# WKV cross-attention, Hadamard-transformed FFN and top-two mixture-of-experts over 2048 tokens

A Trainium2 kernel in Tile, and a series of changes to it. Each change is traced through the code, then its result is given.

The kernel takes 2048 tokens in eight steps of 256 and keeps activations feature-major in `v4` tiles; each step runs layer norm, a scan-based `wkv`, and a gated FFN whose second weight is first put through a 2048-point Hadamard transform (`fwht_kj`, `fwht_i`, with the DRAM tile `turned` between them). Generators interleave the vector, scalar and GpSimd work of neighbouring steps with the matmuls of the current FFN. `dispatch` writes the tokens to `out`, picks two experts per token, and scatters normalised rows with four metadata columns into the DRAM tile `queue`, where each expert owns 2048 rows. The expert phase reads the first `CAP` = 640 rows of each expert's segment, runs that expert's FFN and adds the weighted result into `out` by indirect DMA; longer queues go through `longer`. Semaphores and slots come from the dependencies tracked by `tile.TileContext`.

## The inputs

The reference program's inputs, by name, type and shape:

~~~text
x: float32 [8, 256, 512]
ctx_2048: float32 [8, 256, 512]
g_xattn: float32 [2]
g_ffn: float32 [2]
L0_xattn_w: float32 [512]
L0_xattn_u: float32 [512]
L0_ffn_W1: float32 [2048, 512]
L0_ffn_W2: float32 [512, 2048]
L0_ffn_W3: float32 [2048, 512]
L1_xattn_time_decay: float32 [512]
L1_xattn_time_first: float32 [512]
L1_ffn_gate_w: float32 [8, 512]
L1_ffn_w1: float32 [8, 1024, 512]
L1_ffn_w2: float32 [8, 512, 1024]
L1_ffn_w3: float32 [8, 1024, 512]
~~~

## The kernel

This version passes the check below.

~~~python
from contextlib import ExitStack
import concourse.bass as bass
import concourse.tile as tile
from concourse import mybir
from concourse._compat import with_exitstack
from concourse.masks import make_identity
FP = mybir.dt.float32
U32 = mybir.dt.uint32
I32 = mybir.dt.int32
AF = mybir.ActivationFunctionType
ALU = mybir.AluOpType
AX = mybir.AxisListType
PSUM = bass.MemoryType.PSUM
DRAM = bass.MemoryType.DRAM
P = 128
T = 256
NS = 8
NT = NS * T
NB = T // P
D = 512
DC = D // P
TG = 512
NG = 4
H0 = 2048
HH = 1024
KC = HH // P
NE = 8
EPS = 1e-5
NEG = -1e38
JITTER2 = 0.02
PARTS = ((0, 256), (256, 384))
CAP = 640
ROW = D + 4
NOBODY = 60000.0
@with_exitstack
def flamingo_kernel(
    ctx: ExitStack,
    tc: tile.TileContext,
    xT: bass.AP,
    ctxT: bass.AP,
    g_xattn: bass.AP,
    g_ffn: bass.AP,
    w0: bass.AP,
    u0: bass.AP,
    W1T: bass.AP,
    W2T: bass.AP,
    W3T: bass.AP,
    td1: bass.AP,
    tf1: bass.AP,
    gateT: bass.AP,
    w1T: bass.AP,
    w2T: bass.AP,
    w3T: bass.AP,
    had: bass.AP,
    out: bass.AP,
):
    nc = tc.nc
    const = ctx.enter_context(tc.tile_pool(name="const", bufs=1))
    wts = ctx.enter_context(tc.tile_pool(name="wts", bufs=2))
    work = ctx.enter_context(tc.tile_pool(name="work", bufs=2))
    small = ctx.enter_context(tc.tile_pool(name="small", bufs=2))
    dram = ctx.enter_context(tc.tile_pool(name="dram", bufs=1, space=DRAM))
    ps_gl = ctx.enter_context(tc.tile_pool(name="ps_gl", bufs=3, space=PSUM))
    ps_o = ctx.enter_context(tc.tile_pool(name="ps_o", bufs=3, space=PSUM))
    ps_st = ctx.enter_context(tc.tile_pool(name="ps_st", bufs=2, space=PSUM))
    def v4(name):
        return work.tile([P, DC, T], FP, tag="v4", name=name, bufs=11)
    def u2(shape, name):
        return work.tile(shape, FP, tag="u2", name=name, bufs=16)
    def h1(width, name):
        return work.tile([P, width], FP, tag="h1", name=name, bufs=18)
    def flat(ap):
        return ap.rearrange("p a t -> p (a t)")
    queue = dram.tile([NE * NT, ROW], FP, name="queue")
    x_in = xT.rearrange("(c p) t -> p c t", p=P)
    ctx_in = ctxT.rearrange("(c p) t -> p c t", p=P)
    x = {}
    def load_x(s):
        x[s] = v4(f"x{s}")
        nc.sync.dma_start(out=x[s], in_=x_in[:, :, s * T : (s + 1) * T])
    def load_ctx(l, s):
        t = v4(f"c{l}_{s}")
        nc.sync.dma_start(out=t, in_=ctx_in[:, :, s * T : (s + 1) * T])
        return t
    def load_w13(src1, src3, name):
        a = wts.tile([P, DC, HH], FP, tag="w1", name=f"w1_{name}")
        b = wts.tile([P, DC, HH], FP, tag="w3", name=f"w3_{name}")
        nc.sync.dma_start(out=a, in_=src1.rearrange("(c p) h -> p c h", p=P))
        nc.sync.dma_start(out=b, in_=src3.rearrange("(c p) h -> p c h", p=P))
        return a, b
    def load_w2(src, name):
        a = wts.tile([P, KC, D], FP, tag="w2", name=f"w2_{name}")
        nc.sync.dma_start(out=a, in_=src.rearrange("(k p) d -> p k d", p=P))
        return a
    def load_const(src, shape, name):
        t = const.tile(shape, FP, tag=name, name=name)
        nc.scalar.dma_start(out=t, in_=src)
        return t
    load_x(0)
    first_ctx = load_ctx(0, 0)
    w2h = [wts.tile([P, KC, D], FP, tag="w2", name=f"w2_{n}") for n in "ab"]
    turned = dram.tile([H0, D], FP, name="turned")
    def by_kj(ap, i):
        return ap.rearrange("(k j i) d -> i k j d", j=8, i=16)[i]
    for i in range(16):
        nc.sync.dma_start(out=w2h[i // KC][:, i % KC, :], in_=by_kj(W2T, i))
    wcol = [load_const(w0, [P, DC], "w0c"), load_const(td1, [P, DC], "w1c")]
    ucol = [load_const(u0, [P, DC], "u0c"), load_const(tf1, [P, DC], "u1c")]
    tgx = load_const(g_xattn.partition_broadcast(P), [P, 2], "tgx")
    tgf = load_const(g_ffn.partition_broadcast(P), [P, 2], "tgf")
    hadm = load_const(had, [P, P], "hadm")
    gate = load_const(gateT, [P, DC, NE], "gate")
    w13 = [load_w13(W1T[:, :HH], W3T[:, :HH], "a")]
    def constant(shape, name, dt=FP):
        return const.tile(shape, dt, tag=name, name=name)
    mean_m = constant([P, P], "mean_m")
    nc.vector.memset(mean_m, 1.0 / D)
    ones = constant([P, P], "ones")
    nc.vector.memset(ones, 1.0)
    mhalf = constant([P, 1], "mhalf")
    nc.vector.memset(mhalf, -0.5)
    ident = constant([P, P], "ident")
    make_identity(nc, ident)
    before = constant([P, P], "before")
    nc.gpsimd.affine_select(
        out=before, in_=ones, compare_op=ALU.is_gt, fill=0.0, base=0,
        pattern=[[1, P]], channel_multiplier=-1,
    )
    rank = constant([P, NE], "rank")
    home = constant([P, NE], "home")
    for e in range(NE):
        nc.vector.memset(rank[:, e : e + 1], float(NE - e))
        nc.vector.memset(home[:, e : e + 1], float(e * NT))
    token_i = constant([P, NT // P], "token_i", I32)
    nc.gpsimd.iota(token_i, pattern=[[P, NT // P]], base=0, channel_multiplier=1)
    token = constant([P, NT // P], "token")
    nc.vector.tensor_copy(token, token_i)
    taken = constant([P, NB, NE], "taken")
    nc.vector.memset(taken, 0.0)
    empty = constant([P, 1, ROW], "empty")
    nc.gpsimd.memset(empty[:, :, :D], 0.0)
    nc.gpsimd.memset(empty[:, :, D:], NOBODY)
    def clear_queues():
        for e in range(NE):
            nc.sync.dma_start(
                out=queue[e * NT : e * NT + CAP, :].rearrange("(b p) d -> p b d", p=P),
                in_=empty.to_broadcast([P, CAP // P, ROW]),
            )
            yield
    had16 = constant([P, P], "had16")
    nc.vector.tensor_tensor(had16, hadm, hadm[:, 112:113].to_broadcast([P, P]), ALU.mult)
    for base, sign in ((0, 1), (15, -1)):
        nc.gpsimd.affine_select(
            out=had16, in_=had16, compare_op=ALU.is_ge, fill=0.0, base=base,
            pattern=[[-16 * sign, 8], [0, 16]], channel_multiplier=sign,
        )
    nc.scalar.activation(tgx, tgx, AF.Tanh)
    nc.scalar.activation(tgf, tgf, AF.Tanh)
    tgf_half = constant([P, 1], "tgf_half")
    nc.vector.tensor_scalar(tgf_half, tgf[:, 1:2], 0.5, None, ALU.mult)
    nc.scalar.activation(wcol[1], wcol[1], AF.Exp)
    nc.vector.tensor_scalar(wcol[1], wcol[1], -1.0, None, ALU.mult)
    ncol = []
    for i in range(2):
        t = constant([P, DC], f"n{i}c")
        nc.vector.tensor_scalar(t, ucol[i], -1.0, None, ALU.mult)
        ncol.append(t)
    def layernorm(src, dst, name):
        s2 = u2([P, 2, T], f"s2_{name}")
        s1 = h1(T, f"s1_{name}")
        nc.gpsimd.tensor_tensor(s2, src[:, 0:2, :], src[:, 2:4, :], ALU.add)
        nc.gpsimd.tensor_tensor(s1, s2[:, 0, :], s2[:, 1, :], ALU.add)
        yield
        mean = ps_st.tile([P, 1, T], FP, tag="st", name=f"mean_{name}")
        nc.tensor.matmul(mean[:, 0, :], lhsT=mean_m, rhs=s1, start=True, stop=True)
        nc.vector.tensor_tensor(dst, src, mean.to_broadcast([P, DC, T]), ALU.subtract)
        yield
        sq = v4(f"sq_{name}")
        nc.scalar.activation(sq, dst, AF.Square)
        q2 = u2([P, 2, T], f"q2_{name}")
        q1 = h1(T, f"q1_{name}")
        nc.gpsimd.tensor_tensor(q2, sq[:, 0:2, :], sq[:, 2:4, :], ALU.add)
        nc.gpsimd.tensor_tensor(q1, q2[:, 0, :], q2[:, 1, :], ALU.add)
        yield
        var = ps_st.tile([P, NB], FP, tag="st", name=f"var_{name}")
        for b in range(NB):
            nc.tensor.matmul(
                var[:, b : b + 1], lhsT=q1[:, b * P : (b + 1) * P], rhs=mean_m[:, 0:1], start=True, stop=True
            )
        rs = small.tile([P, NB], FP, tag="rs", name=f"rs_{name}", bufs=4)
        nc.vector.tensor_scalar(rs, var, EPS, None, ALU.add)
        nc.gpsimd.tensor_tensor(rs, rs, mhalf.to_broadcast([P, NB]), ALU.pow)
        yield
        rstd = ps_st.tile([P, 1, T], FP, tag="st", name=f"rstd_{name}")
        for b in range(NB):
            nc.tensor.transpose(rstd[:, 0, b * P : (b + 1) * P], rs[:, b : b + 1].to_broadcast([P, P]), ident)
        nc.vector.tensor_tensor(dst, dst, rstd.to_broadcast([P, DC, T]), ALU.mult)
        yield
    def wkv(l, s, cx=None):
        if cx is None:
            cx = load_ctx(l, s)
        k = v4(f"k{l}_{s}")
        yield from layernorm(x[s], k, f"k{l}_{s}")
        for hf in range(2):
            cs = slice(2 * hf, 2 * hf + 2)
            kk, vv, xx = k[:, cs, :], cx[:, cs, :], x[s][:, cs, :]
            o = u2([P, 2, T + 1], f"o_{l}_{s}_{hf}")
            p, q = (u2([P, 2 * T + 1], f"{n}_{l}_{s}_{hf}") for n in "pq")
            a2, e2, ev, dd, aa, ee = (
                u2([P, 2, T], f"{n}_{l}_{s}_{hf}") for n in ("a2", "e2", "ev", "dd", "aa", "ee")
            )
            nc.gpsimd.memset(o[:, :, 0:1], NEG)
            nc.gpsimd.memset(p[:, 0:1], 0.0)
            nc.gpsimd.memset(q[:, 0:1], 0.0)
            for j in range(2):
                c = 2 * hf + j
                nc.vector.tensor_tensor_scan(
                    o[:, j, 1:], wcol[l][:, c : c + 1].to_broadcast([P, T]), kk[:, j, :], NEG, ALU.add, ALU.max
                )
            old, new = o[:, :, :T], o[:, :, 1:]
            nc.vector.tensor_tensor(a2, old, new, ALU.subtract)
            nc.vector.tensor_tensor(e2, kk, new, ALU.subtract)
            nc.vector.tensor_tensor(dd, kk, old, ALU.subtract)
            yield
            for j in range(2):
                c = 2 * hf + j
                nc.scalar.activation(a2[:, j, :], a2[:, j, :], AF.Exp, bias=wcol[l][:, c : c + 1])
            nc.scalar.activation(e2, e2, AF.Exp)
            nc.gpsimd.tensor_tensor(ev, e2, vv, ALU.mult)
            for j in range(2):
                c = 2 * hf + j
                nc.scalar.activation(aa[:, j, :], dd[:, j, :], AF.Relu, bias=ucol[l][:, c : c + 1])
                nc.scalar.activation(ee[:, j, :], dd[:, j, :], AF.Relu, scale=-1.0, bias=ncol[l][:, c : c + 1])
            nc.scalar.activation(aa, aa, AF.Exp, scale=-1.0)
            nc.scalar.activation(ee, ee, AF.Exp, scale=-1.0)
            yield
            nc.vector.tensor_tensor_scan(q[:, 1:], flat(a2), flat(e2), 0.0, ALU.mult, ALU.add)
            nc.vector.tensor_tensor_scan(p[:, 1:], flat(a2), flat(ev), 0.0, ALU.mult, ALU.add)
            nc.gpsimd.tensor_tensor(ev, ee, vv, ALU.mult)
            yield
            nc.vector.tensor_tensor(flat(e2), q[:, : 2 * T], flat(aa), ALU.mult)
            nc.vector.tensor_tensor(e2, e2, ee, ALU.add)
            nc.gpsimd.tensor_tensor(flat(a2), p[:, : 2 * T], flat(aa), ALU.mult)
            nc.gpsimd.tensor_tensor(a2, a2, ev, ALU.add)
            nc.vector.reciprocal(e2, e2)
            yield
            nc.vector.tensor_tensor(a2, a2, e2, ALU.mult)
            nc.vector.scalar_tensor_tensor(xx, a2, tgx[:, l : l + 1], xx, ALU.mult, ALU.add)
            yield
    def transform(mat, i, scale):
        w = w2h[i // KC][:, i % KC, :]
        ps = ps_o.tile([P, D], FP, tag="o", name=f"fw_{i}")
        nc.tensor.matmul(ps, lhsT=mat, rhs=w, start=True, stop=True)
        nc.scalar.activation(w, ps, AF.Copy, scale=scale)
    def fwht_kj():
        for i in range(16):
            transform(hadm, i, 1.0)
            if i % 4 == 3:
                lo = i - 3
                for m in range(lo, i + 1):
                    nc.sync.dma_start(out=by_kj(turned, m), in_=w2h[m // KC][:, m % KC, :])
            yield
    def fwht_i():
        for h in range(2):
            nc.sync.dma_start(
                out=w2h[h], in_=turned[h * HH : (h + 1) * HH, :].rearrange("(k p) d -> p k d", p=P)
            )
        yield
        for k in range(16):
            transform(had16, k, 0.5 / H0 ** 0.5)
            yield
    def dispatch(s):
        for b in range(NB):
            tp = ps_st.tile([P, D], FP, tag="st", name=f"xt_{s}_{b}")
            for c in range(DC):
                nc.tensor.transpose(tp[:, c * P : (c + 1) * P], x[s][:, c, b * P : (b + 1) * P], ident)
            xt = u2([P, D], f"xr_{s}_{b}")
            nc.scalar.copy(xt, tp)
            r0 = (s * NB + b) * P
            nc.sync.dma_start(out=out[r0 : r0 + P, :], in_=xt)
            yield
        m = v4(f"m_{s}")
        yield from layernorm(x[s], m, f"m_{s}")
        lg_ps = ps_st.tile([P, NB, NE], FP, tag="st", name=f"lg_{s}")
        for b in range(NB):
            for c in range(DC):
                nc.tensor.matmul(
                    lg_ps[:, b, :],
                    lhsT=m[:, c, b * P : (b + 1) * P],
                    rhs=gate[:, c, :],
                    start=(c == 0),
                    stop=(c == DC - 1),
                )
        def full(name):
            return small.tile([P, NB, NE], FP, tag=name, name=f"{name}_{s}")
        def col(name):
            return small.tile([P, NB, 1], FP, tag=name, name=f"{name}_{s}")
        def wide(t):
            return t.to_broadcast([P, NB, NE])
        def each(t):
            return t.rearrange("p (o e) -> p o e", o=1).to_broadcast([P, NB, NE])
        lg, ab, fac, df, pos, sel = (full(n) for n in ("lg", "ab", "fac", "df", "pos", "sel"))
        oh = [full("oh0"), full("oh1")]
        mx, sm = col("mx"), col("sm")
        meta = small.tile([P, NB, 4], FP, tag="meta", name=f"meta_{s}")
        nc.vector.tensor_copy(meta[:, :, 0], token[:, s * NB : (s + 1) * NB])
        nc.vector.tensor_copy(lg, lg_ps)
        nc.vector.scalar_tensor_tensor(ab, lg, -1.0, lg, ALU.mult, ALU.max)
        for r in range(2):
            nc.vector.tensor_reduce(mx, lg, AX.X, ALU.max)
            nc.vector.tensor_tensor(pos, lg, wide(mx), ALU.is_equal)
            nc.vector.tensor_tensor(pos, pos, each(rank), ALU.mult)
            nc.vector.tensor_reduce(sm, pos, AX.X, ALU.max)
            if r == 0:
                nc.vector.tensor_copy(meta[:, :, 1:2], sm)
            nc.vector.tensor_tensor(oh[r], each(rank), wide(sm), ALU.is_equal)
            nc.vector.tensor_tensor(fac, ab, wide(mx), ALU.max)
            nc.vector.tensor_tensor(df, wide(mx), lg, ALU.subtract)
            nc.vector.scalar_tensor_tensor(fac, fac, JITTER2, df, ALU.mult, ALU.is_ge)
            nc.scalar.activation(df, df, AF.Exp, scale=-1.0)
            nc.vector.tensor_tensor(df, df, fac, ALU.mult)
            nc.vector.tensor_reduce(sm, df, AX.X, ALU.add)
            nc.vector.reciprocal(sm, sm)
            nc.vector.tensor_scalar(meta[:, :, 2 + r : 3 + r], sm, tgf_half, None, ALU.mult)
            if r == 0:
                nc.vector.scalar_tensor_tensor(lg, oh[0], -1e30, lg, ALU.mult, ALU.add)
            yield
        nc.vector.tensor_tensor(sel, oh[0], oh[1], ALU.add)
        nc.vector.tensor_tensor(taken[:, 1, :], taken[:, 0, :], sel[:, 0, :], ALU.add)
        n_ps = ps_st.tile([P, NB, NE], FP, tag="st", name=f"n_{s}")
        nc.tensor.matmul(n_ps, lhsT=before, rhs=sel, start=True, stop=False)
        nc.tensor.matmul(n_ps, lhsT=ones, rhs=taken, start=False, stop=True)
        nc.vector.tensor_tensor(taken[:, 0, :], taken[:, 1, :], sel[:, 1, :], ALU.add)
        nc.vector.tensor_tensor(pos, n_ps, each(home), ALU.add)
        places = []
        for r in range(2):
            nc.vector.tensor_tensor(oh[r], oh[r], pos, ALU.mult)
            nc.vector.tensor_reduce(sm, oh[r], AX.X, ALU.add)
            pl = small.tile([P, NB], U32, tag=f"pl{r}", name=f"pl{r}_{s}")
            nc.vector.tensor_copy(pl, sm[:, :, 0])
            places.append(pl)
        yield
        for b in range(NB):
            tp = ps_st.tile([P, D], FP, tag="st", name=f"mt_{s}_{b}")
            for c in range(DC):
                nc.tensor.transpose(tp[:, c * P : (c + 1) * P], m[:, c, b * P : (b + 1) * P], ident)
            row = u2([P, ROW], f"row_{s}_{b}")
            nc.scalar.copy(row[:, :D], tp)
            nc.gpsimd.tensor_copy(row[:, D:ROW], meta[:, b, :])
            for r in range(2):
                nc.gpsimd.indirect_dma_start(
                    out=queue[:, :],
                    out_offset=bass.IndirectOffsetOnAxis(ap=places[r][:, b : b + 1], axis=0),
                    in_=row,
                    in_offset=None,
                )
            yield
    def hidden(xn, w1, w3, k, width, name):
        cols = slice(k * P, (k + 1) * P)
        if 2 * width <= 512:
            both = ps_gl.tile([P, 2, width], FP, tag="gl", name=f"gl_{name}")
            gp, lp = both[:, 0, :], both[:, 1, :]
        else:
            gp = ps_gl.tile([P, width], FP, tag="gl", name=f"gp_{name}")
            lp = ps_gl.tile([P, width], FP, tag="gl", name=f"lp_{name}")
        for ps, w in ((gp, w1), (lp, w3)):
            for c in range(DC):
                nc.tensor.matmul(ps, lhsT=w[:, c, cols], rhs=xn(c), start=(c == 0), stop=(c == DC - 1))
        t = h1(width, f"t_{name}")
        nc.scalar.activation(t, gp, AF.Tanh, scale=0.5)
        nc.vector.scalar_tensor_tensor(t, t, 1.0, gp, ALU.add, ALU.mult)
        nc.vector.tensor_tensor(t, t, lp, ALU.mult)
        return t
    def run(bg, n):
        for _ in range(n):
            if next(bg, bg) is bg:
                return
    def chain(*gens):
        for gen in gens:
            yield from gen
    def take(gen):
        for _ in gen:
            pass
    xns = {}
    def ffn_norm(s):
        xns[s] = v4(f"xn_{s}")
        yield from layernorm(x[s], xns[s], f"f_{s}")
    def ffn_hidden(s, bg, n):
        hs = []
        for k in range(2 * KC):
            hs.append(hidden(lambda c: xns[s][:, c, :], *w13[k // KC], k % KC, T, f"f{s}_{k}"))
            run(bg, n)
        return hs
    def ffn_out(s, hs, bg, n):
        for c in range(DC):
            o = ps_o.tile([P, T], FP, tag="o", name=f"o_f{s}_{c}")
            for k in range(2 * KC):
                nc.tensor.matmul(
                    o, lhsT=w2h[k // KC][:, k % KC, c * P : (c + 1) * P], rhs=hs[k],
                    start=(k == 0), stop=(k == 2 * KC - 1),
                )
                if k % 4 == 3:
                    run(bg, n)
            nc.vector.scalar_tensor_tensor(
                x[s][:, c, :], o, tgf[:, 0:1], x[s][:, c, :], ALU.mult, ALU.add
            )
    experts = {}
    def load_expert(e):
        a, b = load_w13(w1T[e], w3T[e], f"e{e}")
        experts[e] = (a, b, load_w2(w2T[e], f"e{e}"))
    def unpack(e, mt, n, name):
        who = small.tile([P, n], U32, tag="who", name=f"who_{name}")
        nc.vector.tensor_copy(who, mt[:, :, 0])
        wt, wb = (small.tile([P, n], FP, tag=t, name=f"{t}_{name}") for t in ("wt", "wb"))
        first = float(NE - e)
        nc.vector.scalar_tensor_tensor(wt, mt[:, :, 1], first, mt[:, :, 2], ALU.is_equal, ALU.mult)
        nc.vector.scalar_tensor_tensor(wb, mt[:, :, 1], first, mt[:, :, 3], ALU.not_equal, ALU.mult)
        nc.vector.tensor_tensor(wt, wt, wb, ALU.add)
        return who, wt
    def turn(r, dsts, name):
        tp = ps_st.tile([P, DC, P], FP, tag="st", name=f"rt_{name}")
        for c in range(DC):
            nc.tensor.transpose(tp[:, c, :], r[:, c * P : (c + 1) * P], ident)
        for dst, cs in dsts:
            nc.scalar.copy(dst, tp[:, cs, :])
    def read_part(e, lo, width, name):
        per = DC if DC * width <= DC * T else 2
        tiles = [v4(f"q_{name}_{i}") for i in range(DC // per)]
        views = [
            t.rearrange("p c t -> p (c t)")[:, : per * width].rearrange("p (c t) -> p c t", c=per)
            for t in tiles
        ]
        for b in range(width // P):
            r0 = e * NT + lo + b * P
            bs = slice(b * P, (b + 1) * P)
            r = u2([P, D], f"r_{name}_{b}")
            nc.sync.dma_start(out=r, in_=queue[r0 : r0 + P, :D])
            turn(r, [(v[:, :, bs], slice(i * per, (i + 1) * per)) for i, v in enumerate(views)], f"{name}_{b}")
            yield
        parts[name] = lambda c: views[c // per][:, c % per, :]
    parts, metas = {}, {}
    def prepare(e):
        n = CAP // P
        mt = small.tile([P, n, 4], FP, tag="mt", name=f"mt_{e}")
        nc.sync.dma_start(
            out=mt, in_=queue[e * NT : e * NT + CAP, D:ROW].rearrange("(b p) d -> p b d", p=P)
        )
        metas[e] = unpack(e, mt, n, f"e{e}")
        yield
        for i, (lo, width) in enumerate(PARTS):
            yield from read_part(e, lo, width, f"{e}_{i}")
    def old_rows(who, b, name):
        g = u2([P, D], f"g_{name}")
        nc.gpsimd.indirect_dma_start(
            out=g, out_offset=None, in_=out[:, :],
            in_offset=bass.IndirectOffsetOnAxis(ap=who[:, b : b + 1], axis=0),
            bounds_check=NT - 1, oob_is_err=False,
        )
        return g
    def new_rows(who, wt, b, g, y):
        nc.vector.scalar_tensor_tensor(g, y, wt[:, b : b + 1], g, ALU.mult, ALU.add)
        nc.gpsimd.indirect_dma_start(
            out=out[:, :],
            out_offset=bass.IndirectOffsetOnAxis(ap=who[:, b : b + 1], axis=0),
            in_=g, in_offset=None, bounds_check=NT - 1, oob_is_err=False,
        )
    def expert_part(e, xq, lo, width, name, bg, n):
        w1, w3, w2 = experts[e]
        who, wt = metas[e]
        blocks = range(lo // P, (lo + width) // P)
        g = {b: old_rows(who, b, f"{name}_{b}") for b in blocks}
        ys = {b: ps_o.tile([P, D], FP, tag="o", name=f"y_{name}_{b}") for b in blocks}
        pending = []
        def add(k, t):
            for b in blocks:
                i = (b - blocks[0]) * P
                nc.tensor.matmul(
                    ys[b], lhsT=t[:, i : i + P], rhs=w2[:, k, :], start=(k == 0), stop=(k == KC - 1)
                )
        for k in range(KC):
            pending.append((k, hidden(xq, w1, w3, k, width, f"{name}_{k}")))
            if k > 0:
                add(*pending.pop(0))
            run(bg, n)
        add(*pending.pop(0))
        for b in blocks:
            new_rows(who, wt, b, g[b], ys[b])
    bg = chain(wkv(0, 0, first_ctx), ffn_norm(0))
    fw = fwht_kj()
    run(bg, 2)
    for _ in fw:
        run(bg, 1)
    fw = fwht_i()
    run(fw, 1)
    load_x(1)
    w13.append(load_w13(W1T[:, HH:], W3T[:, HH:], "b"))
    for _ in bg:
        run(fw, 1)
    take(fw)
    for s in range(NS):
        gens = []
        if s + 1 < NS:
            gens += [wkv(0, s + 1), ffn_norm(s + 1)]
        if s > 0:
            gens += [wkv(1, s - 1), dispatch(s - 1)]
        else:
            gens += [clear_queues()]
        bg = chain(*gens)
        if s + 2 < NS:
            load_x(s + 2)
        hs = ffn_hidden(s, bg, 2)
        ffn_out(s, hs, bg, 2)
        take(bg)
    load_expert(0)
    take(chain(wkv(1, NS - 1), dispatch(NS - 1)))
    n_ps = ps_st.tile([P, NE], FP, tag="st", name="n_all")
    nc.tensor.matmul(n_ps, lhsT=ones, rhs=taken[:, 0, :], start=True, stop=True)
    length = constant([P, NE], "length")
    nc.vector.tensor_copy(length, n_ps)
    more = constant([1, NE + 1], "more")
    over = constant([1, NE], "over")
    nc.vector.memset(more, 0.0)
    for lo in range(CAP, NT, P):
        nc.vector.tensor_scalar(over, length[0:1, :], float(lo), None, ALU.is_gt)
        nc.vector.tensor_tensor(more[:, :NE], more[:, :NE], over, ALU.add)
    nc.vector.tensor_reduce(more[:, NE:], more[:, :NE], AX.X, ALU.add)
    more_i = constant([1, NE + 1], "more_i", I32)
    nc.vector.tensor_copy(more_i, more)
    take(prepare(0))
    for e in range(NE):
        if e + 1 < NE:
            load_expert(e + 1)
        bg = prepare(e + 1) if e + 1 < NE else iter(())
        for i, (lo, width) in enumerate(PARTS):
            expert_part(e, parts[f"{e}_{i}"], lo, width, f"{e}_{i}", bg, 1)
        take(bg)
    at = constant([P, 1], "at")
    def longer(e, n):
        experts[e] = (*load_w13(w1T[e], w3T[e], f"l{e}"), load_w2(w2T[e], f"l{e}"))
        nc.vector.tensor_scalar(at, token[:, 0:1], float(CAP), None, ALU.add)
        with tc.For_i(0, n, 1):
            used, row_f = (small.tile([P, 1], FP, tag=t, name=f"{t}_{e}") for t in ("used", "row_f"))
            row_i = small.tile([P, 1], U32, tag="row_i", name=f"row_i_{e}")
            nc.vector.tensor_scalar(row_f, length[:, e : e + 1], -1.0, None, ALU.add)
            nc.vector.tensor_tensor(used, at, row_f, ALU.is_le)
            nc.vector.tensor_tensor(row_f, at, row_f, ALU.min)
            nc.vector.tensor_scalar(row_f, row_f, float(e * NT), None, ALU.add)
            nc.vector.tensor_copy(row_i, row_f)
            nc.vector.tensor_scalar(at, at, float(P), None, ALU.add)
            r = u2([P, ROW], f"r_l{e}")
            nc.gpsimd.indirect_dma_start(
                out=r, out_offset=None, in_=queue[:, :],
                in_offset=bass.IndirectOffsetOnAxis(ap=row_i[:, 0:1], axis=0),
            )
            mt = small.tile([P, 1, 4], FP, tag="mt", name=f"mt_l{e}")
            nc.vector.tensor_copy(mt[:, 0, :], r[:, D:ROW])
            nc.vector.tensor_scalar(mt[:, 0, 0:1], mt[:, 0, 0:1], -NOBODY, None, ALU.add)
            nc.vector.tensor_tensor(mt[:, 0, 0:1], mt[:, 0, 0:1], used, ALU.mult)
            nc.vector.tensor_scalar(mt[:, 0, 0:1], mt[:, 0, 0:1], NOBODY, None, ALU.add)
            metas[e] = unpack(e, mt, 1, f"l{e}")
            t = v4(f"q_l{e}")
            turn(r, [(t[:, :, :P], slice(0, DC))], f"l{e}")
            expert_part(e, lambda c: t[:, c, :P], 0, P, f"l{e}", iter(()), 0)
    total = nc.values_load(more_i[0:1, NE : NE + 1], min_val=0, max_val=NE * (NT - CAP) // P)
    with tc.If(total > 0):
        for e in range(NE):
            n = nc.values_load(more_i[0:1, e : e + 1], min_val=0, max_val=(NT - CAP) // P)
            with tc.If(n > 0):
                longer(e, n)
def kernel(**inputs):
    import numpy as np
    import concourse.bacc as bacc
    from concourse.bass_utils import run_bass_kernel_spmd
    a = {n: np.asarray(v) for n, v in inputs.items()}
    def cols(v):
        return v.reshape(DC, P).T
    had = np.array([[1.0]], np.float32)
    while had.shape[0] < P:
        had = np.block([[had, had], [had, -had]])
    laid = {
        "xT": a["x"].reshape(-1, D).T,
        "ctxT": a["ctx_2048"].reshape(-1, D).T,
        "g_xattn": a["g_xattn"],
        "g_ffn": a["g_ffn"],
        "w0": cols(a["L0_xattn_w"]),
        "u0": cols(a["L0_xattn_u"]),
        "W1T": a["L0_ffn_W1"].T,
        "W2T": a["L0_ffn_W2"].T,
        "W3T": a["L0_ffn_W3"].T,
        "td1": cols(a["L1_xattn_time_decay"]),
        "tf1": cols(a["L1_xattn_time_first"]),
        "gateT": a["L1_ffn_gate_w"].T.reshape(DC, P, NE).transpose(1, 0, 2),
        "w1T": a["L1_ffn_w1"].transpose(0, 2, 1),
        "w2T": a["L1_ffn_w2"].transpose(0, 2, 1),
        "w3T": a["L1_ffn_w3"].transpose(0, 2, 1),
        "had": had,
    }
    nc = bacc.Bacc("TRN2", target_bir_lowering=False, num_devices=1)
    arrays, args = {}, []
    for name, v in laid.items():
        v = np.ascontiguousarray(v)
        arrays[f"in_{name}"] = v
        args.append(nc.dram_tensor(f"in_{name}", v.shape, mybir.dt.from_np(v.dtype), kind="ExternalInput").ap())
    args.append(nc.dram_tensor("out_0", (NG * TG, D), FP, kind="ExternalOutput").ap())
    with tile.TileContext(nc) as tc:
        flamingo_kernel(tc, *args)
    r = run_bass_kernel_spmd(nc, [arrays], core_ids=[0])
    return r.results[0]["out_0"].reshape(a["x"].shape)
~~~

## The check

Each version is built for the chip and then run in the instruction-level simulator with its race detector on. The run must end, and the outputs must be finite and agree with the reference within bounds. A version can fail by a data race (a PSUM bank conflict among them), a semaphore race, a deadlock, NaN or inf, wrong values, a read of memory that it has not written, or a refusal by the build. The simulator fills memory that was never written with NaN and refuses most reads of bytes that still belong to an earlier tile. Tile gives a tile its slot at its first write; tiles of one tag take their slots in the order in which the code first writes them, while other ready work may be reordered; a deadlock over slots is found when the kernel is built.

## Change 1, to the kernel above

~~~diff
--- before.py
+++ after.py
@@ -110,7 +110,10 @@
     tgf = load_const(g_ffn.partition_broadcast(P), [P, 2], "tgf")
     hadm = load_const(had, [P, P], "hadm")
     gate = load_const(gateT, [P, DC, NE], "gate")
+    w2h = [load_w2(W2T[:HH, :], "a"), load_w2(W2T[HH:, :], "b")]
     w13 = [load_w13(W1T[:, :HH], W3T[:, :HH], "a")]
+    load_x(1)
+    w13.append(load_w13(W1T[:, HH:], W3T[:, HH:], "b"))
     def constant(shape, name, dt=FP):
         return const.tile(shape, dt, tag=name, name=name)
     mean_m = constant([P, P], "mean_m")
~~~

The change adds `load_w2` loads that rebind `w2h` before the `constant` tiles, and adds an earlier `load_x(1)` and second `w13` load, leaving the existing ones in place. Two things are to be checked: whether every `w1` and `w3` tile obtains a slot without waiting on work behind it, and whether the rows in `w2h` are in the order `fwht_kj` and `fwht_i` assume.

The pool `wts` has `bufs=2`, and tags `w1` and `w3` now receive "a", "b" and, after `run(fw, 1)`, "b" again. The third pair needs the slots of "a", which `ffn_hidden` reads through `w13[k // KC]` up to s = 7. That index is only 0 or 1, so no line reads `w13[2]`. The FFN work does not wait for this load, and ready work may pass it. `load_expert(0)` then takes whichever slots come free next. No circle forms.

The nested functions use the rebound `w2h`. `load_w2` puts row 128i + q on partition q of slice i, but `by_kj(turned, m)` stores slice i, partition p as row 16p + i. After `transform(hadm, i, 1.0)`, row 16p + i of `turned` holds the sum over q of had[p, q] times row 128i + q. `had16` then mixes the i. Row 16p + i therefore ends as row 128i + p of the true transform.

The two indices agree only where 15p = 127i, which is rows 0 and 2047. In `ffn_out` the other 2046 hidden units meet another unit's weights, so `out` is finite and wrong.

Verdict: it gives wrong values.

Result: the version gave wrong values.

~~~text
output 0 (8, 256, 512): relative error 7.036e-01 (under 2e-2 is asked for); farthest at (7, 51, 409): -2.6599700450897217 for 4.1864423751831055
~~~

## Change 2, to the kernel above

~~~diff
--- before.py
+++ after.py
@@ -100,10 +100,10 @@
     first_ctx = load_ctx(0, 0)
     w2h = [wts.tile([P, KC, D], FP, tag="w2", name=f"w2_{n}") for n in "ab"]
     turned = dram.tile([H0, D], FP, name="turned")
-    def by_kj(ap, i):
-        return ap.rearrange("(k j i) d -> i k j d", j=8, i=16)[i]
+    def by_jk(ap, i):
+        return ap.rearrange("(k j i) d -> i j k d", j=8, i=16)[i]
     for i in range(16):
-        nc.sync.dma_start(out=w2h[i // KC][:, i % KC, :], in_=by_kj(W2T, i))
+        nc.sync.dma_start(out=w2h[i // KC][:, i % KC, :], in_=by_jk(W2T, i))
     wcol = [load_const(w0, [P, DC], "w0c"), load_const(td1, [P, DC], "w1c")]
     ucol = [load_const(u0, [P, DC], "u0c"), load_const(tf1, [P, DC], "u1c")]
     tgx = load_const(g_xattn.partition_broadcast(P), [P, 2], "tgx")
@@ -146,7 +146,6 @@
                 out=queue[e * NT : e * NT + CAP, :].rearrange("(b p) d -> p b d", p=P),
                 in_=empty.to_broadcast([P, CAP // P, ROW]),
             )
-            yield
     had16 = constant([P, P], "had16")
     nc.vector.tensor_tensor(had16, hadm, hadm[:, 112:113].to_broadcast([P, P]), ALU.mult)
     for base, sign in ((0, 1), (15, -1)):
@@ -252,13 +251,13 @@
         ps = ps_o.tile([P, D], FP, tag="o", name=f"fw_{i}")
         nc.tensor.matmul(ps, lhsT=mat, rhs=w, start=True, stop=True)
         nc.scalar.activation(w, ps, AF.Copy, scale=scale)
-    def fwht_kj():
+    def fwht_jk():
         for i in range(16):
             transform(hadm, i, 1.0)
             if i % 4 == 3:
                 lo = i - 3
                 for m in range(lo, i + 1):
-                    nc.sync.dma_start(out=by_kj(turned, m), in_=w2h[m // KC][:, m % KC, :])
+                    nc.sync.dma_start(out=by_jk(turned, m), in_=w2h[m // KC][:, m % KC, :])
             yield
     def fwht_i():
         for h in range(2):
@@ -486,7 +485,7 @@
         for b in blocks:
             new_rows(who, wt, b, g[b], ys[b])
     bg = chain(wkv(0, 0, first_ctx), ffn_norm(0))
-    fw = fwht_kj()
+    fw = fwht_jk()
     run(bg, 2)
     for _ in fw:
         run(bg, 1)
@@ -497,14 +496,13 @@
     for _ in bg:
         run(fw, 1)
     take(fw)
+    clear_queues()
     for s in range(NS):
         gens = []
         if s + 1 < NS:
             gens += [wkv(0, s + 1), ffn_norm(s + 1)]
         if s > 0:
             gens += [wkv(1, s - 1), dispatch(s - 1)]
-        else:
-            gens += [clear_queues()]
         bg = chain(*gens)
         if s + 2 < NS:
             load_x(s + 2)
~~~

The change replaces `by_kj` with `by_jk`, swapping the `j` and `k` order of each slice, and turns `clear_queues` into a plain function called before the main loop. Two things are to be checked: whether the `hadm` transform commutes with the new row order when loads and `turned` writes both use `by_jk`, and whether all clears of `queue` are ordered before the scatters in `dispatch`.

`by_jk(ap, i)` takes rows 128k + 16j + i and lays them on partition 16j + k, with j in 0..7 and k in 0..15. `had` grows by `np.block([[had, had], [had, -had]])`, so the sign at (p, q) depends only on how many one bits p and q share. That count splits into the j bits plus the k bits, whichever stand higher. `transform(hadm, i, 1.0)` thus performs the same sum over j and k, and the store through `by_jk(turned, m)` returns each partition to row 128k + 16j + i. `turned` is in natural row order, and `fwht_i` finds partition 16j + i, as `had16` needs.

Without a `yield`, `clear_queues()` is an ordinary call. It emits eight DMAs, each covering 640 rows from `e * NT`, and `empty` has both its memsets earlier. The first scatter is in `dispatch(0)`, which enters `gens` at s = 1. Its `out=queue[:, :]` overlaps every clear, so the write-after-write tracking makes it wait for all eight.

Verdict: it passes the check.

Result: the version passed the check.

## Change 3, on top of change 2

~~~diff
--- before.py
+++ after.py
@@ -146,6 +146,7 @@
                 out=queue[e * NT : e * NT + CAP, :].rearrange("(b p) d -> p b d", p=P),
                 in_=empty.to_broadcast([P, CAP // P, ROW]),
             )
+            yield
     had16 = constant([P, P], "had16")
     nc.vector.tensor_tensor(had16, hadm, hadm[:, 112:113].to_broadcast([P, P]), ALU.mult)
     for base, sign in ((0, 1), (15, -1)):
~~~

The change puts a `yield` back into the loop of `clear_queues`, whose call stands as a bare statement before the main loop. Two things are to be checked: whether the DMAs from `empty` into `queue` are issued by that call, and whether every row of `queue` that `prepare` and `read_part` read has been written beforehand.

A function whose body holds a `yield` returns a generator when it is called, and none of its body runs until something iterates it. The statement `clear_queues()` before `for s in range(NS):` stores that generator nowhere, and `gens` holds only `wkv`, `ffn_norm` and `dispatch`. The eight DMAs that copy `empty` into `queue` are therefore never emitted.

The remaining writers of `queue` are the scatters in `dispatch`: 2048 tokens with two rows each, which is 4096 rows. `prepare` reads `queue[e * NT : e * NT + CAP, D:ROW]` for eight experts, which is 8 × 640 = 5120 rows. At least 1024 of those rows were never written. By the mean of 512, some expert has at least 128 unwritten rows in its 640.

The load of `mt` reads the four metadata columns of such rows, ahead of the row loads in `read_part`, and the simulator returns NaN for them. A chip would be harmed too: without `NOBODY` in column `D`, `bounds_check=NT - 1` has no reliable index by which to drop these rows.

Verdict: it produces NaN or inf.

Result: the version produced NaN or inf.

~~~text
NonfiniteError: queue_78 has 1608 nan elements, 62.81250000000001%
~~~
